# A change to a kernel

A Trainium2 kernel in raw Bass. Each change is traced through the code before it is run; then its result is given, and at the end why.

## The inputs

The reference program's inputs, by name, type and shape:

~~~text
x: float32 [4, 512, 128]
ctx_1024: float32 [4, 77, 128]
itok_BxS_0_1023: int32 [4, 512]
itok_BxS2_0_2047: int32 [4, 77]
mask_Bx1xSxS2_if1: int32 [4, 1, 512, 77]
L0_xattn_W_out: float32 [128, 128]
L0_xattn_b_out: float32 [128]
L0_ffn_W1: float32 [8, 128, 512]
L0_ffn_b1: float32 [8, 512]
L0_ffn_W2: float32 [8, 512, 128]
L0_ffn_b2: float32 [8, 128]
L0_ffn_Wr: float32 [128, 8]
L0_ffn_br: float32 [8]
L1_xattn_W_q: float32 [128, 128]
L1_xattn_b_q: float32 [128]
L1_xattn_W_k: float32 [128, 128]
L1_xattn_b_k: float32 [128]
L1_xattn_W_v: float32 [128, 128]
L1_xattn_b_v: float32 [128]
L1_ffn_router_w: float32 [128, 8]
L1_ffn_router_b: float32 [8]
L1_ffn_sw1: float32 [128, 256]
L1_ffn_sb1: float32 [256]
L1_ffn_sw2: float32 [256, 128]
L1_ffn_sb2: float32 [128]
L1_ffn_rw1: float32 [8, 128, 256]
L1_ffn_rb1: float32 [8, 256]
L1_ffn_rw2: float32 [8, 256, 128]
L1_ffn_rb2: float32 [8, 128]
L2_xattn_q1_w: float32 [128, 128]
L2_xattn_q2_w: float32 [128, 128]
L2_xattn_kv1_w: float32 [256, 128]
L2_xattn_kv2_w: float32 [256, 128]
L2_xattn_proj_w: float32 [128, 128]
L2_xattn_proj_b: float32 [128]
L2_xattn_norm_w: float32 [128]
L2_xattn_lambda_1: float32 [1, 16, 1, 1]
L2_xattn_lambda_2: float32 [1, 16, 1, 1]
L2_ffn_Wg: float32 [128, 8]
L2_ffn_bg: float32 [8]
L2_ffn_W1: float32 [8, 128, 512]
L2_ffn_b1: float32 [8, 512]
L2_ffn_W2: float32 [8, 512, 128]
L2_ffn_b2: float32 [8, 128]
L3_xattn_Wqkv: float32 [384, 128]
L3_xattn_Wout: float32 [128, 128]
L3_xattn_b_out: float32 [128]
L3_xattn_Wgate: float32 [128, 128]
L3_xattn_b_gate: float32 [128]
L3_xattn_gamma: float32 [128]
L3_xattn_beta: float32 [128]
L3_ffn_rms_weight: float32 [128]
L3_ffn_gate_w: float32 [8, 128]
L3_ffn_w1: float32 [8, 448, 128]
L3_ffn_w2: float32 [8, 128, 448]
L3_ffn_w3: float32 [8, 448, 128]
~~~

## The kernel

This version passes the check below. Parts that the changes do not touch are left out, as marked.

~~~python
from contextlib import ExitStack
import numpy as np
import concourse.bass as bass
from concourse import mybir
F32 = mybir.dt.float32
F32R = mybir.dt.float32r
I32 = mybir.dt.int32
U32 = mybir.dt.uint32
ALU = mybir.AluOpType
ACT = mybir.ActivationFunctionType
AX = mybir.AxisListType
P = 128
B, S, K, D = 4, 512, 77, 128
NT = B * S // P
TG = S // P
NG = NT // TG
H, HD = 16, D // 16
# ... lines 18 to 34 left out
TILES = 2 * B * S // SLOTS + E - 1
ROW = D + 1
# ... lines 37 to 61 left out
FFNS = {
# ... lines 63 to 67 left out
PACK = {"L2f": 4 * P + 4 * D + 4 + D, "L3f": 2 * 4 * 112 + 4 * D}
def build(nc, x_in, par_in, mask_in, w_in, out, sorted_x, sorted_y):
    ctx = ExitStack()
    def sb(name, shape, dt=F32):
        return ctx.enter_context(nc.sbuf_tensor(name, shape, dt))
    def under(name, widths, skip=()):
        with ExitStack() as freed:
            tensors = []
            for i, n in enumerate(widths):
                if i < len(skip) and skip[i]:
                    freed.enter_context(nc.sbuf_tensor(f"{name}_skip{i}", [P, skip[i]], F32))
                tensors.append(freed.enter_context(nc.sbuf_tensor(f"{name}{i}", [P, n], F32R)))
            return tensors
    def plain_sem(name):
        return ctx.enter_context(nc.semaphore(name))
    roles = {}
    class Signal:
        def __init__(self, role, total):
            sm, base = roles.get(role) or (ctx.enter_context(nc.semaphore(role)), 0)
            self.sem, self.base, self.total = sm, base, total
            roles[role] = (sm, base + total)
        def at(self, n):
            return self.base + n
    def sem(name, total=1):
        return Signal(name, total)
    with ctx:
        X = sb("X", [P, NT, D])
        q2_low = under("q2_low", [NT * P])[0]
        xn = sb("xn", [P, NT, D])
        x_low = under("x_low", [NT * P])[0]
        xnT = sb("xnT", [P, NT * P])
        x_up = under("x_up", [NT * P])[0]
        qa = sb("qa", [P, NT * P])
        q2_up = under("q2_up", [NT * P])[0]
# ... lines 102 to 107 left out
        regA = sb("regA", [P, 8192])
        kb_0 = under("kb_0", [4 * H * K], skip=[4096])[0]
        kb_2 = under("kb_2", [8 * H * K])[0]
        w_halves = under("w_halves", [4 * 512], skip=[4096 + 4 * H * K])[0]
        halves_3 = under("halves_3", [8 * 4 * 112], skip=[(2 * NT + 16) * ROW + 8 * D])[0]
        halves_2 = under("halves_2", [4 * 512], skip=[4 * PACK["L2f"]])[0]
# ... lines 114 to 120 stand in the diff
        k1T = sb("k1T", [P, B * K])
        k2T = sb("k2T", [P, B * K])
# ... lines 123 to 132 left out
        lam = sb("lam", [P, H])
# ... lines 134 to 173 left out
        PS = ctx.enter_context(nc.psum_tensor("PS", [P, 8, 512], F32))
        def pc(name, rows=P):
            at, n = COLUMN[name]
            return par[0:rows, at:at + n]
# ... lines 178 to 185 left out
        v_step = plain_sem("vector_step")
# ... lines 187 to 192 left out
            def one(self):
                self.n += 1
                return 1
# ... lines 196 to 241 left out
        def kv_stage(tag):
# ... lines 243 to 257 left out
            def bank(i):
                return i - 1 if tag == "L0x" else 6 + i % 2
# ... lines 260 to 316 left out
            def vector_keys(v, st):
                for i, w in enumerate(keysW):
# ... lines 319 to 323 left out
                    elif tag == "L2x":
                        nc.vector.tensor_copy((k1T, k2T)[i][:, :], src).then_inc(kv_read.sem, 1)
                    else:
                        nc.vector.tensor_tensor((k2T, k3T)[i][:, 0:B * K].rearrange("p (b k) -> p b k", b=B),
# ... lines 328 to 333 stand in the diff
            def vector_values(v, st):
                if tag == "L0x":
# ... lines 336 to 382 left out
                    v.wait_ge(kv_first["upper"].sem, kv_first["upper"].at(g + 1))
                    nc.vector.tensor_tensor(x_low[:, cols], xnT[:, cols], x_up[:, cols].bitcast(F32), ALU.subtract)\
                        .then_inc(kv_first["q_ready"].sem, 1)
                vector_blocks(v, st, (0, 1, 2))
            keys_ready = {"L0x": (kv_read, 1), "L1x": (kv_read, 1), "L2x": (kv_read, 2)}.get(tag)
            return dict(parts=parts, pool=pool_ctx if tag == "L3x" else None, tensor_start=tensor_start,
                        vector_start=vector_start, keysT=keysT, kT_ready=keys_ready or (kT_ready, 1),
                        all_read=(kv_read, total))
        def norm_stage(tag, x_ready, twice=False, post=None, before=None):
# ... lines 392 to 394 left out
            xT_psum = sem("xT_psum", NG)
# ... lines 396 to 401 left out
            def vector_functions(v, st):
                def statistics(g):
                    c = slice(TG * g, TG * g + TG)
                    for t in range(TG * g, TG * g + TG):
                        x_ready(v, t)
                        nc.vector.bn_stats(stats[:, t, :], X[:, t, :]).then_inc(v_step, st.one())
                    v.wait_ge(v_step, st.n)
                    for t in range(TG * g, TG * g + TG):
                        nc.vector.bn_aggr(mv[:, t, :], stats[:, t, :]).then_inc(v_step, st.one())
                    v.wait_ge(v_step, st.n)
                    if twice:
                        nc.vector.tensor_scalar(vare[:, 1, c], mv[:, c, 1], 1.0 + LN_EPS, LN_EPS * LN_EPS, ALU.mult, ALU.add)\
                            .then_inc(v_step, st.one())
                    nc.vector.tensor_scalar(vare[:, 0, c], mv[:, c, 1], LN_EPS, None, ALU.add).then_inc(v_step, st.one())
                    v.wait_ge(v_step, st.n)
                    v.sem_inc(var_ready.sem, 1)
                def apply(g):
                    v.wait_ge(rstd_ready.sem, rstd_ready.at(g + 1))
                    for t in range(TG * g, TG * g + TG):
                        dst = qa[:, t * D:t * D + D] if twice else xn[:, t, :]
                        r = rstd[:, 1 if twice else 0, t:t + 1]
                        nc.vector.tensor_scalar(dst, X[:, t, :], mv[:, t, 0:1], r, ALU.subtract, ALU.mult).then_inc(xn_ready.sem, 1)
                return statistics, apply
            def vector_tile(v, st, t):
                statistics, apply = vector_functions(v, st)
                if t % TG == TG - 1 and t < NT - 1:
# ... lines 428 to 437 stand in the diff
                    statistics(g)
                if g:
                    apply(g - 1)
            def vector(v, st):
                statistics, apply = vector_functions(v, st)
                if taken == NG:
                    return
                for g in range(taken, NG + 1):
                    if g < NG:
                        statistics(g)
                    if g > taken:
                        apply(g - 1)
            def pool_group(p, g):
# ... lines 451 to 465 left out
            def transpose_group(pe, g):
                pe.wait_ge(xn_ready.sem, xn_ready.at(TG * (g + 1)))
                if g >= 2:
                    read = upper_ready or xT_ready
                    pe.wait_ge(read.sem, read.at(g - 1))
# ... lines 471 to 474 left out
                last.then_inc(xT_psum.sem, 1)
            def tensor(pe, route=None):
                for g in range(NG - 1 if before == "ffn" else 0, NG):
                    transpose_group(pe, g)
                    if route and g:
# ... lines 480 to 500 stand in the diff
            q_used = sem("q_rotated" if tag == "L3x" else "q_copied", n * NG)
# ... lines 502 to 539 stand in the diff
                    a.wait_ge(q_sum.sem, q_sum.at(g + 1))
                    nc.scalar.activation(x_up[:, c], qb[:, c], ACT.Copy).then_inc(q_up.sem, 1)
            def vector(v, st):
                def lower(g):
                    c = slice(g * 512, g * 512 + 512)
                    v.wait_ge(q_up.sem, q_up.at(g + 1))
                    nc.vector.tensor_tensor(x_low[:, c], qb[:, c], x_up[:, c].bitcast(F32), ALU.subtract)\
                        .then_inc(q_ready.sem, 1)
                for g in range(NG):
                    c = slice(g * 512, g * 512 + 512)
                    v.wait_ge(q_psum.sem, q_psum.at(2 * g + 1))
                    nc.vector.tensor_tensor(qa[:, c], PS[:, 4, :], pc("cos"), ALU.mult).then_inc(q_used.sem, 1)
                    v.wait_ge(q_psum.sem, q_psum.at(2 * g + 2))
                    nc.vector.tensor_tensor(qb[:, c], PS[:, 5, :], pc("sin"), ALU.mult).then_inc(q_used.sem, 1)
                    v.wait_ge(q_used.sem, q_used.at(2 * g + 2))
                    nc.vector.tensor_tensor(qb[:, c], qa[:, c], qb[:, c], ALU.add).then_inc(q_sum.sem, 1)
                    if g:
# ... lines 557 to 562 stand in the diff
            units = NT * sets
            q = [(x_up, x_low), (q2_up, q2_low)]
            scale = {"L0x": float(D) ** -0.5, "L2x": float(HD) ** -0.5, "L3x": 1.0}[tag]
            key_halves = halves_of[tag][:, 0:2 * sets * B * K].rearrange("p (s u n) -> p s u n", s=sets, u=2)
            kb_ready = sem("kb_ready", 2 * sets * B)
            scores_ready = sem("scores", units)
            scores_used = sem("scores_used", units)
            to_shift = sem("to_shift", 0 if sets == 2 else units)
            shifted = sem("shifted_2" if sets == 2 else "shifted", units)
# ... lines 572 to 580 left out
            x_done = sem("x_done", NT)
# ... lines 582 to 621 left out
            def after_unit(u):
                d = u - (sets - 1) - lag
                return d // sets if d >= 0 and d % sets == 0 else None
            def tensor(pe):
# ... lines 626 to 633 stand in the diff
                    for r in range(RG):
                        keys_up, keys_low = (kb[:, s, b % 2, i, HR * r:HR * r + HR, :] for i in range(2))
# ... lines 636 to 669 left out
                    nc.tensor.transpose(PS[:, 7, 0:P], (oc2 if tag == "L2x" else oc)[:, t % 2, :], ident)\
# ... lines 671 to 714 left out
            def vector(v, st):
# ... lines 716 to 775 left out
                def finish(t):
# ... lines 777 to 789 left out
                    nc.vector.tensor_tensor(gdiff[:, t % 2, :], att, xn[:, t, :], ALU.subtract).then_inc(v_step, st.one())
# ... lines 791 to 794 left out
                def gate_out(t):
# ... lines 796 to 798 left out
                    v.wait_ge(v_step, st.n)
# ... lines 800 to 810 stand in the diff
                    done = after_unit(u) if u < units + lag else None
                    if tag == "L3x" and u >= 2:
# ... lines 813 to 827 left out
                        after_nm["vector_tile"](v, st, final)
# ... lines 829 to 832 left out
            def scalar(a, st):
# ... lines 834 to 839 left out
                for u in range(units + lag + (tag == "L3x")):
# ... lines 841 to 845 left out
                    if u < units:
                        for i, blocks in enumerate(groups):
# ... lines 848 to 857 left out
                            if full < width:
                                rows = BLOCKS[-1][2]
                                nc.scalar.activation(hT[0:rows, u % 2, i, full:width], PS[0:rows, bank, full:width],
                                                     ACT.Copy).then_inc(pT_ready.sem, 1)
                    if u + 1 < units:
                        exps(u + 1)
            def spread_keys(p, b, s, i):
                if b >= 2:
                    p.wait_ge(scores_ready.sem, scores_ready.at(sets * TG * (b - 1)))
                keysT = key_halves[:, s, i, b * K:b * K + K].unsqueeze(1).to_broadcast([P, H, K])
# ... lines 868 to 874 stand in the diff
                    src, (up, low) = kv["keysT"][s], (key_halves[:, s, i, :] for i in range(2))
                    if tag == "L3x":
                        nc.gpsimd.tensor_scalar(low, src, float(HD) ** -0.5, None, ALU.mult).then_inc(p_step, st.one())
                        p.wait_ge(p_step, st.n)
                        src = low
                    nc.gpsimd.tensor_scalar(up.bitcast(F32R), src, 1.0, None, ALU.mult).then_inc(p_step, st.one())
# ... lines 881 to 889 stand in the diff
                    nc.gpsimd.tensor_tensor(score[:, u % 3, :, :], score[:, u % 3, :, :],
                                            mx[:, u % 3, :].unsqueeze(2).to_broadcast([P, H, K]), ALU.subtract)\
                        .then_inc(shifted.sem, 1)
                for t in range(NT):
# ... lines 894 to 909 left out
                    if tag == "L2x":
# ... lines 911 to 914 left out
                        nc.gpsimd.tensor_tensor(osr[:, t % 2:t % 2 + 1], oss[:, t % 2:t % 2 + 1], mhalf[:, 0:1],
# ... lines 916 to 922 stand in the diff
            exp_ready = sem("exp", B)
# ... lines 924 to 926 left out
            x_done = sem("x_done", NT)
            def tensor(pe):
                def scores(b):
                    pe.wait_ge(q_ready.sem, q_ready.at(b + 1))
# ... lines 931 to 937 left out
                read, n_read = kv["all_read"]
                pe.wait_ge(read.sem, read.at(n_read))
                scores(0)
# ... lines 941 to 946 stand in the diff
                    last.then_inc(pT_psum.sem, 1)
                    pe.wait_ge(pT_ready.sem, pT_ready.at(b + 1))
                    if b >= 2:
                        pe.wait_ge(x_done.sem, x_done.at(TG * (b - 1)))
# ... lines 951 to 954 left out
            def vector(v, st):
                def shift(b):
                    v.wait_ge(scores_ready.sem, scores_ready.at(b + 1))
                    ps = PS[:, b % 2, 0:TG * K].rearrange("p (j k) -> p j k", j=TG)
                    m = mx[:, b % 2, 0:TG]
                    nc.vector.tensor_reduce(m, ps, AX.X, ALU.max).then_inc(v_step, st.one())
                    v.wait_ge(v_step, st.n)
                    nc.vector.tensor_tensor(score[:, b % 2, 0:TG, :], ps, m.unsqueeze(2).to_broadcast([P, TG, K]),
                                            ALU.subtract).then_inc(shifted.sem, 1)
                shift(0)
                for b in range(B):
                    if b + 1 < B:
                        shift(b + 1)
                    v.wait_ge(exp_ready.sem, exp_ready.at(b + 1))
                    r = rec[:, b % 2, 0:TG]
                    nc.vector.tensor_reduce(r, score[:, b % 2, 0:TG, :], AX.X, ALU.add).then_inc(v_step, st.one())
                    v.wait_ge(v_step, st.n)
                    nc.vector.reciprocal(r, r).then_inc(v_step, st.one())
                    v.wait_ge(v_step, st.n)
                    v.wait_ge(o_psum.sem, o_psum.at(b + 1))
                    for j in range(TG):
                        t = TG * b + j
                        nc.vector.scalar_tensor_tensor(X[:, t, :], PS[:, 4 + b % 2, j * P:j * P + P], r[:, j:j + 1],
                                                       X[:, t, :], ALU.mult, ALU.add).then_inc(x_done.sem, 1)
                        after_nm["vector_tile"](v, st, t)
            def scalar(a, st):
                def exps(b):
                    a.wait_ge(shifted.sem, shifted.at(b + 1))
                    nc.scalar.activation(score[:, b % 2, 0:TG, :], score[:, b % 2, 0:TG, :], ACT.Exp,
                                         scale=float(D) ** -0.5).then_inc(exp_ready.sem, 1)
                exps(0)
                for b in range(B):
                    a.wait_ge(pT_psum.sem, pT_psum.at(b + 1))
                    nc.scalar.activation(hT[0:K, b % 2, 0, :], PS[0:K, 2 + b % 2, :], ACT.Copy).then_inc(pT_ready.sem, 1)
                    if b + 1 < B:
                        exps(b + 1)
# ... lines 991 to 1019 left out
                        nc.tensor.matmul(PS[:, 7, i * P:i * P + P], pc("before"), oh, start=True, stop=True)
# ... lines 1021 to 1041 left out
            def scalar(a, st):
                a.wait_ge(e_in.sem, e_in.at(1))
                nc.scalar.activation(rt[:, 1, :, :], rt[:, 1, :, :], ACT.Exp).then_inc(e_out.sem, 1)
# ... lines 1045 to 1182 left out
        def sparse_route(tag, x_ready):
# ... lines 1184 to 1232 left out
                nc.tensor.matmul(place, pc("before"), onehots[:, :, t0:t1, :], start=True, stop=False)
# ... lines 1234 to 1238 left out
                    nc.tensor.matmul(within, pc("before"), onehots[:, :, t0:t1, :], start=True, stop=False)
# ... lines 1240 to 1247 left out
            def statistics(v, st, g):
                c = slice(TG * g, TG * g + TG)
                for t in range(TG * g, TG * g + TG):
                    x_ready(v, t)
                    nc.vector.bn_stats(stats[:, t, :], X[:, t, :]).then_inc(v_step, st.one())
                v.wait_ge(v_step, st.n)
                for t in range(TG * g, TG * g + TG):
                    nc.vector.bn_aggr(mv[:, t, :], stats[:, t, :]).then_inc(v_step, st.one())
                v.wait_ge(v_step, st.n)
                if tag == "L3f":
                    nc.vector.tensor_scalar(vare[:, 1, c], mv[:, c, 1], 1.0 + RMS_EPS, LN_EPS * RMS_EPS, ALU.mult, ALU.add)\
                        .then_inc(v_step, st.one())
                nc.vector.tensor_scalar(vare[:, 0, c], mv[:, c, 1], LN_EPS, None, ALU.add).then_inc(v_step, st.one())
                v.wait_ge(v_step, st.n)
                v.sem_inc(var_ready.sem, 1)
            def apply(v, st, g):
                v.wait_ge(rstd_ready.sem, rstd_ready.at(g + 1))
                for t in range(TG * g, TG * g + TG):
                    nc.vector.tensor_scalar(rows[:, 0, t, 0:D], X[:, t, :], mv[:, t, 0:1], rstd[:, 1 if tag == "L3f" else 0, t:t + 1],
                                            ALU.subtract, ALU.mult).then_inc(rows_ready.sem, 1)
# ... lines 1268 to 1340 left out
                    nc.vector.tensor_copy(ids, pc("row_ids").rearrange("p (a t) -> p a t", a=2)).then_inc(ids_ready.sem, 1)
# ... lines 1342 to 1460 left out
            return dict(logits_group=logits_group, ranks_unit=ranks_unit, rows_read=rows_read, logits_read=logits_read,
                        ranks_read=ranks_read, tensor_rows=tensor_rows, tensor_logits=tensor_logits, tensor_ranks=tensor_ranks,
# ... lines 1463 to 1469 stand in the diff
                if f:
# ... lines 1471 to 1475 left out
            halves = (halves_3 if gated else halves_2)[:, :].rearrange("p (b m u h) -> p b m u h", b=2, m=mats, u=2)
            x_slots, y_slots, pack_slots, y_back = tile_rows[tag], tile_out[tag], packs[tag], returned[tag]
            y_bank, x_bank = (6, 7) if gated else (4, 3)
            per_pack = [len(range(i, TILES, 4)) for i in range(4)]
# ... lines 1480 to 1482 left out
            y_scattered = [sem(f"y_scattered{i}", 32 * per_pack[i]) for i in range(4)]
            y_back_loaded = [sem(f"y_back_loaded{g}", 32) for g in range(NG)]
# ... lines 1485 to 1492 left out
            h_ready = sem("tile_h_gated" if gated else "tile_h", TILES * chunks)
# ... lines 1494 to 1496 left out
            x_done = sem("moe_x_done", NT)
# ... lines 1498 to 1501 left out
                return pack_slots[0:rows, i % 4, mats * hid:mats * hid + chunks * D].rearrange("p (c d) -> p c d", c=chunks)
# ... lines 1503 to 1508 stand in the diff
                    if i >= 4:
                        sp.wait_ge(y_ready.sem, y_ready.at(i - 3))
                    sp.dma_start(pack_slots[:, i % 4, :], w_in[tag][0][:, bass.ds(experts[i], 1), :].rearrange("p o c -> p (o c)"))\
                        .then_inc(pack_loaded[i % 4].sem, 16)
                def load_rows(i):
                    if i >= 8:
                        sp.wait_ge(y_scattered[i % 4].sem, y_scattered[i % 4].at(32 * (i // 4 - 1)))
# ... lines 1516 to 1539 left out
                    if i + 2 < TILES:
                        load_rows(i + 2)
# ... lines 1542 to 1551 stand in the diff
                    if i:
                        pe.wait_ge(xT_low.sem, xT_low.at(i))
                    for j in range(2):
                        last = nc.tensor.transpose(PS[:, x_bank, j * P:j * P + P], x_slots[:, i % 8, j, 0:D], ident)
                    last.then_inc(xT_psum.sem, 1)
# ... lines 1557 to 1595 left out
            def scalar(a, st):
# ... lines 1597 to 1628 left out
                for i in range(TILES):
# ... lines 1630 to 1635 left out
                    if gated:
                        a.wait_ge(y_psum.sem, y_psum.at(i + 1))
                        if i >= 4:
# ... lines 1639 to 1644 stand in the diff
                    for t in range(TG * g, TG * g + TG):
                        nc.scalar.activation(y_back[:, 1, t, :], y_back[:, 1, t, :], ACT.Copy, scale=gate[:, 1, t:t + 1])\
# ... lines 1647 to 1709 left out
            def pool(p, st):
                def lower_weights(i):
                    if gated:
                        p.wait_ge(w_up_ready.sem, w_up_ready.at(i + 1))
                        nc.gpsimd.tensor_tensor(halves[:, i % 2, 0, 1, :], firsts(i)[0], halves[:, i % 2, 0, 0, :].bitcast(F32),
                                                ALU.subtract).then_inc(w_low[0].sem, 1)
                lower_weights(0)
                lower_weights(1)
                for i in range(TILES):
# ... lines 1719 to 1721 left out
                    for j in range(2):
                        at = x_slots[:, i % 8, j, D:D + 1].bitcast(U32)
                        nc.gpsimd.indirect_dma_start(sorted_y, bass.IndirectOffsetOnAxis(ap=at, axis=0), y_slots[:, i % 4, j, :], None,
# ... lines 1725 to 1730 stand in the diff
        def ffn_stage(tag, nm, ro, kv=None, after_nm=None):
            kv_parts = kv["parts"] if kv else {}
# ... lines 1733 to 1736 left out
            upper_ready, logits_read, x_first = nm["upper_ready"], ro["logits"], ro["x_first"]
            c = FFNS[tag]
            n_e, chunks, rows, gated = c["experts"], c["chunks"], c["rows"], c["gated"]
            w1, w3, w2 = views(tag)
            steps = n_e * NG
            h_psum = sem("h_psum", steps * chunks)
            h_ready = sem("h_gated" if gated else "h", steps * chunks)
# ... lines 1744 to 1747 left out
            y_used = sem("y_used", TG * steps)
            if gated:
                s_ready = sem("silu", steps * chunks)
            def tensor(pe):
# ... lines 1752 to 1786 left out
                pe.wait_ge(upper_ready.sem, upper_ready.at(NG))
                hidden(0)
                ro["tensor_counts"](pe)
                for n in range(steps):
                    if n + 1 < steps:
                        hidden(n + 1)
                    output(n)
# ... lines 1794 to 1801 stand in the diff
                ro["scalar"](a, st)
                for i in range(steps * chunks):
                    n, k = i // chunks, i % chunks
                    if n == 3 and k == 0:
                        ro["scalar_b2"](a, st)
                    if k == 0:
                        kv_part("scalar", n, a, st)
                    a.wait_ge(h_psum.sem, h_psum.at(i + 1))
                    if gated:
                        if i >= 2:
                            a.wait_ge(h_ready.sem, h_ready.at(i - 1))
                        nc.scalar.activation(gact[0:rows, i % 2, :], PS[0:rows, i % 2, :], c["act"]).then_inc(s_ready.sem, 1)
                    else:
                        if k == 0 and n >= 2:
                            a.wait_ge(y_psum.sem, y_psum.at(n - 1))
                        col = (n // NG) * chunks + k
                        nc.scalar.activation(hT[:, n % 2, k, :], PS[:, i % 4, :], c["act"],
                                             bias=pc(f"{tag}_b1")[:, col:col + 1]).then_inc(h_ready.sem, 1)
            def vector(v, st):
# ... lines 1821 to 1839 left out
                for n in range(steps):
# ... lines 1841 to 1848 left out
                    for j in range(TG):
                        t = TG * g + j
                        if n >= NG:
                            v.wait_ge(y_used.sem, y_used.at(TG * (n - NG) + j + 1))
                        nc.vector.scalar_tensor_tensor(X[:, t, :], PS[:, 4 + n % 2, j * P:j * P + P],
                                                       wts[:, t, e:e + 1], X[:, t, :], ALU.mult, ALU.add)\
# ... lines 1855 to 1861 stand in the diff
                    p.wait_ge(h_psum.sem, h_psum.at(chunks * NG * (e - 1)))
                ws = [w1, w3] if gated else [w1]
                for m, w in enumerate(ws):
                    nc.gpsimd.tensor_copy(halves[:, e % 2, m, 0, :], w[:, e, :]).then_inc(p_step, st.one())
                p.wait_ge(p_step, st.n)
                for m, w in enumerate(ws):
                    ins = nc.gpsimd.tensor_tensor(halves[:, e % 2, m, 1, :], w[:, e, :],
                                                  halves[:, e % 2, m, 0, :].bitcast(F32), ALU.subtract)
                    ins.then_inc(*((w_split.sem, 1) if w is ws[-1] else (p_step, st.one())))
                p.wait_ge(p_step, st.n)
            def pool_early(p, st):
                split_weights(p, st, 0)
            def pool(p, st):
                for g in range(NG):
                    p.wait_ge(upper_ready.sem, upper_ready.at(g + 1))
                    p.wait_ge(logits_read.sem, logits_read.at(g + 1))
                    cols = slice(g * 512, g * 512 + 512)
                    nc.gpsimd.tensor_tensor(x_low[:, cols], xnT[:, cols], upper[:, cols].bitcast(F32), ALU.subtract)\
                        .then_inc(x_split.sem, 1)
                for e in range(1, n_e):
# ... lines 1882 to 1888 stand in the diff
            nc.vector.memset(vaug[:, :, H:H + 1, 0:HD], 0.0).then_inc(v_step, st.one())
# ... lines 1890 to 1904 left out
        stages.append(dict(vector=constants_vector, pool=constants_pool))
# ... lines 1906 to 1910 left out
        stages.append(dict(tensor=tensor_start))
        def after(sm, base=0):
# ... lines 1913 to 1915 left out
        def add(st):
            stages.append({k: st.get(k) for k in ("tensor", "vector", "scalar", "pool")})
            return st
# ... lines 1919 to 1921 left out
        for layer in range(4):
            tag = f"L{layer}x"
            next_norm = {}
            if layer == 0:
                kv = kv_stage(tag)
                nm = add(norm_stage(tag, x_ready))
                kv_first.update(upper=nm["upper_ready"], q_ready=sem("x_lower", NG))
# ... lines 1929 to 1931 left out
                add(dict(pool=at["pool_keys"]))
                add(at)
            else:
# ... lines 1935 to 1952 stand in the diff
            x_dones.append(at["x_done"])
            x_ready = after(at["x_done"])
# ... lines 1955 to 1960 stand in the diff
                ff = ffn_stage(tag, nm, route_stage(tag, nm["ready"]), kv, norm_after_ffn)
# ... lines 1962 to 1968 stand in the diff
            x_ready = after(ff["x_done"], ff["base"])
        final = sem("x_final", NT)
# ... lines 1971 to 2001 left out
    scale = n_out / n_in
    inv = 1.0 / scale
    kernel_scale = max(inv, 1.0)
    at = (np.arange(n_out, dtype=np.float64) + 0.5) * inv - 0.5
# ... lines 2006 to 2011 left out
def tables():
    pos = np.arange(128, dtype=np.float64)
    dist = np.abs(pos[None, :] - pos[:, None])
    bias = np.exp(-dist * 0.1) - dist * 0.05
# ... lines 2016 to 2026 left out
    wrap = np.arange(K + P)[None, :] % K == np.arange(K)[:, None]
    before = np.arange(P)[:, None] < np.arange(P)[None, :]
    return dict(ident=np.eye(P), heads=heads, headsc=heads * float(HD) ** -0.5, hmask=hmask, wrap=wrap, before=before, ones=np.ones((P, P)), cos=cos, sin=sin, tbias=tb,
# ... lines 2030 to 2036 stand in the diff
    import concourse.bacc as bacc
    from concourse.bass_utils import run_bass_kernel_spmd
    a = {k: np.asarray(v) for k, v in inp.items()}
# ... lines 2040 to 2055 left out
        L1x_bq=col(a["L1_xattn_b_q"]), L1x_bk=col(a["L1_xattn_b_k"]), L1x_bv=row(a["L1_xattn_b_v"]),
# ... lines 2057 to 2068 left out
    for name, (at, n) in COLUMN.items():
# ... lines 2070 to 2078 left out
        at = 0
# ... lines 2080 to 2098 left out
    for f, ws in w.items():
# ... lines 2100 to 2105 left out
    sorted_y = nc.dram_tensor("sorted_y", (2 * B * S, D), F32).ap()
# ... lines 2107 to 2111 left out
~~~

## The check

Each version is built for the chip and then run in the instruction-level simulator with its race detector on. The run must end, and the outputs must be finite and agree with the reference within bounds. A version can fail by a data race, a semaphore race, a deadlock, NaN or inf, wrong values, a read of memory that it has not written, or a refusal by the build. The simulator fills memory that was never written with NaN and refuses most reads of bytes that still belong to an earlier tile.

## Change 1, to the kernel above

~~~diff
--- before.py
+++ after.py
@@ -114,7 +114,7 @@
         regB = sb("regB", [P, 11264])
         kb_of = {tag: kb[:, :].rearrange("p (s b u h k) -> p s b u h k", b=2, u=2, h=H, k=K)
                  for tag, kb in (("L0x", kb_0), ("L2x", kb_2), ("L3x", kb_3))}
-        halves_of = {"L0x": regB[:, NT * K:4096], "L2x": regB[:, 8 * H * K:], "L3x": regA[:, 4 * H * K:]}
+        halves_of = {"L0x": regB[:, NT * K:4096], "L2x": regA[:, 2 * NT * ROW:], "L3x": regB[:, 4 * PACK["L2f"] + 4 * 512:]}
         vaug = sb("vaug", [K, B, H + 1, VW])
         vblk = sb("vblk", [P, B, NHM * VW])
         vfull = sb("vfull", [P, B, H * VW])
@@ -328,6 +328,11 @@
                                                 src.rearrange("p (b k) -> p b k", b=B),
                                                 pc(("cos", "sin")[i])[:, 0:K].unsqueeze(1).to_broadcast([P, B, K]),
                                                 ALU.mult).then_inc(kv_read.sem, 1)
+                if tag == "L2x":
+                    nc.vector.tensor_tensor(lam[:, :], pc("L2x_lam1"), pc("L2x_lam2"), ALU.subtract).then_inc(v_step, st.one())
+                    v.wait_ge(v_step, st.n)
+                    nc.vector.tensor_scalar(lam[:, :], lam[:, :], 0.1, None, ALU.add).then_inc(v_step, st.one())
+                    v.wait_ge(v_step, st.n)
                 if tag == "L3x":
                     v.wait_ge(kv_read.sem, kv_read.at(first_k + 2))
                     nc.vector.tensor_tensor(k2T[:, :], k2T[:, :], k3T[:, 0:B * K], ALU.add).then_inc(kT_ready.sem, 1)
@@ -428,10 +433,6 @@
                     statistics(t // TG)
                 if t % TG == 0 and t:
                     apply(t // TG - 1)
-            def vector_group(v, st, g):
-                statistics, apply = vector_functions(v, st)
-                statistics(g)
-                apply(g)
             def vector_staggered(v, st, g):
                 statistics, apply = vector_functions(v, st)
                 if g < NG:
@@ -480,21 +481,23 @@
                         route(pe, g - 1)
                 if route:
                     route(pe, NG - 1)
+            def scalar_group(a, g):
+                a.wait_ge(xT_psum.sem, xT_psum.at(g + 1))
+                cols = slice(g * 512, g * 512 + 512)
+                scale, bias = post or (1.0, 0.0)
+                nc.scalar.activation(xnT[:, cols], PS[:, bank + g % 2, :], ACT.Identity, scale=scale,
+                                     bias=bias).then_inc(xT_ready.sem, 1)
+                if upper is not None:
+                    nc.scalar.activation(upper[:, cols], PS[:, bank + g % 2, :], ACT.Identity,
+                                         scale=scale, bias=bias).then_inc(upper_ready.sem, 1)
             def scalar(a, st):
                 for g in range(NG):
-                    a.wait_ge(xT_psum.sem, xT_psum.at(g + 1))
-                    cols = slice(g * 512, g * 512 + 512)
-                    scale, bias = post or (1.0, 0.0)
-                    nc.scalar.activation(xnT[:, cols], PS[:, bank + g % 2, :], ACT.Identity, scale=scale,
-                                         bias=bias).then_inc(xT_ready.sem, 1)
-                    if upper is not None:
-                        nc.scalar.activation(upper[:, cols], PS[:, bank + g % 2, :], ACT.Identity,
-                                             scale=scale, bias=bias).then_inc(upper_ready.sem, 1)
-            return dict(vector=vector, pool=pool, tensor=tensor, scalar=scalar, ready=xT_ready, upper_ready=upper_ready, xn_ready=xn_ready,
-                        vector_tile=vector_tile, vector_group=vector_group, vector_staggered=vector_staggered, pool_group=pool_group,
+                    scalar_group(a, g)
+            return dict(scalar_group=scalar_group, vector=vector, pool=pool, tensor=tensor, scalar=scalar, ready=xT_ready, upper_ready=upper_ready, xn_ready=xn_ready,
+                        vector_tile=vector_tile, vector_staggered=vector_staggered, pool_group=pool_group,
                         plain_ready=plain_ready,
                         transpose_group=transpose_group)
-        def proj_stage(tag, xT_ready):
+        def proj_stage(tag, xT_ready, ff):
             ws = {"L1x": ["L1x_wq"], "L2x": ["L2x_q1", "L2x_q2"], "L3x": ["L3x_q", "L3x_qr"]}[tag]
             n = len(ws)
             q_psum = sem("q_psum", n * NG)
@@ -502,38 +505,45 @@
             q_up = sem("q_upper", {"L1x": 0, "L2x": 2 * NG, "L3x": NG}[tag])
             q_sum = sem("q_sum", NG if tag == "L3x" else 0)
             q_ready = sem("q_ready", NG if tag == "L3x" else 0)
+            def bank(i):
+                return {"L1x": 2 + i % 2, "L2x": (0 if i < 4 else 4) + i % 2, "L3x": 4 + i % 2}[tag]
+            def tensor_group(pe, g):
+                pe.wait_ge(xT_ready.sem, xT_ready.at(g + 1))
+                for s in range(n):
+                    i = n * g + s
+                    if i == 0 and tag != "L3x":
+                        read, n_read = ff["hidden_read"]
+                        pe.wait_ge(read.sem, read.at(n_read))
+                    if i == 4 and tag == "L2x":
+                        read, n_read = ff["sums_read"]
+                        pe.wait_ge(read.sem, read.at(n_read))
+                    elif i >= 2:
+                        pe.wait_ge(q_used.sem, q_used.at(i - 1))
+                    nc.tensor.matmul(PS[:, bank(i), :], pc(ws[s]), xnT[:, g * 512:g * 512 + 512],
+                                     start=True, stop=True).then_inc(q_psum.sem, 1)
             def tensor(pe):
                 for g in range(NG):
-                    pe.wait_ge(xT_ready.sem, xT_ready.at(g + 1))
-                    for s in range(n):
-                        i = n * g + s
-                        if i >= 2:
-                            pe.wait_ge(q_used.sem, q_used.at(i - 1))
-                        nc.tensor.matmul(PS[:, 4 + i % 2, :], pc(ws[s]), xnT[:, g * 512:g * 512 + 512],
-                                         start=True, stop=True).then_inc(q_psum.sem, 1)
+                    tensor_group(pe, g)
             if tag == "L1x":
-                def scalar(a, st):
-                    for i in range(NG):
-                        a.wait_ge(q_psum.sem, q_psum.at(i + 1))
-                        nc.scalar.activation(qa[:, i * 512:i * 512 + 512], PS[:, 4 + i % 2, :], ACT.Identity,
-                                             bias=pc("L1x_bq")).then_inc(q_used.sem, 1)
-                return dict(tensor=tensor, scalar=scalar, ready=q_used, per=n)
+                def scalar_group(a, g):
+                    a.wait_ge(q_psum.sem, q_psum.at(g + 1))
+                    nc.scalar.activation(qa[:, g * 512:g * 512 + 512], PS[:, bank(g), :], ACT.Identity,
+                                         bias=pc("L1x_bq")).then_inc(q_used.sem, 1)
+                return dict(tensor_group=tensor_group, scalar_group=scalar_group, vector_group=None, ready=q_used, per=n)
             if tag == "L2x":
-                def scalar(a, st):
-                    for i in range(2 * NG):
-                        g, s = i // 2, i % 2
-                        a.wait_ge(q_psum.sem, q_psum.at(i + 1))
-                        nc.scalar.activation((x_up, q2_up)[s][:, g * 512:g * 512 + 512], PS[:, 4 + i % 2, :], ACT.Copy)\
+                def scalar_group(a, g):
+                    for s in range(2):
+                        a.wait_ge(q_psum.sem, q_psum.at(2 * g + s + 1))
+                        nc.scalar.activation((x_up, q2_up)[s][:, g * 512:g * 512 + 512], PS[:, bank(2 * g + s), :], ACT.Copy)\
                             .then_inc(q_up.sem, 1)
-                def vector(v, st):
-                    for i in range(2 * NG):
-                        g, s = i // 2, i % 2
+                def vector_group(v, g):
+                    for s in range(2):
                         c = slice(g * 512, g * 512 + 512)
-                        v.wait_ge(q_up.sem, q_up.at(i + 1))
+                        v.wait_ge(q_up.sem, q_up.at(2 * g + s + 1))
                         v.wait_ge(q_psum.sem, q_psum.at(2 * g + 2))
-                        nc.vector.tensor_tensor((x_low, q2_low)[s][:, c], PS[:, 4 + i % 2, :],
+                        nc.vector.tensor_tensor((x_low, q2_low)[s][:, c], PS[:, bank(2 * g + s), :],
                                                 (x_up, q2_up)[s][:, c].bitcast(F32), ALU.subtract).then_inc(q_used.sem, 1)
-                return dict(tensor=tensor, scalar=scalar, vector=vector, ready=q_used, per=2)
+                return dict(tensor_group=tensor_group, scalar_group=scalar_group, vector_group=vector_group, ready=q_used, per=2)
             def scalar(a, st):
                 for g in range(NG):
                     c = slice(g * 512, g * 512 + 512)
@@ -557,6 +567,26 @@
                         lower(g - 1)
                 lower(NG - 1)
             return dict(tensor=tensor, scalar=scalar, vector=vector, ready=q_ready, per=1)
+        def projections_tensor(pe, nm, pj):
+            pj["tensor_group"](pe, 0)
+            nm["transpose_group"](pe, 2)
+            pj["tensor_group"](pe, 1)
+            nm["transpose_group"](pe, 3)
+            pj["tensor_group"](pe, 2)
+            pj["tensor_group"](pe, 3)
+        def projections_scalar(a, nm, pj):
+            nm["scalar_group"](a, 0)
+            for g in range(1, NG):
+                nm["scalar_group"](a, g)
+                pj["scalar_group"](a, g - 1)
+            pj["scalar_group"](a, NG - 1)
+        def projections_vector(v, st, nm, pj):
+            if pj["vector_group"]:
+                pj["vector_group"](v, 0)
+            nm["vector_staggered"](v, st, NG)
+            if pj["vector_group"]:
+                for g in range(1, NG):
+                    pj["vector_group"](v, g)
         def attention_stage(tag, q_ready, q_per, kv, after_nm, route=None, plain_ready=None):
             kb = kb_of[tag]
             sets = 2 if tag == "L2x" else 1
@@ -626,8 +656,8 @@
                 def scores(u):
                     t, s = tile_of(u), u % sets
                     b = t // TG
-                    pe.wait_ge(q_ready.sem, q_ready.at(q_per * (b + 1)))
-                    pe.wait_ge(kb_ready.sem, kb_ready.at(2 * (sets * b + s + 1)))
+                    pe.wait_ge(q_ready.sem, q_ready.at(max(q_per * (b + 1), 4 if tag == "L2x" else 0)))
+                    pe.wait_ge(kb_ready.sem, kb_ready.at(2 * sets * (b + 1) if b == 0 else 2 * (sets * b + s + 1)))
                     if u:
                         pe.wait_ge(scores_used.sem, scores_used.at(u))
                     (up, low), c = q[s], slice(t * P, t * P + P)
@@ -800,11 +830,6 @@
                     v.wait_ge(residual.sem, residual.at(t + 1))
                     nc.vector.scalar_tensor_tensor(X[:, t, :], d, 0.5, X[:, t, :], ALU.mult, ALU.add)\
                         .then_inc(x_done.sem, 1)
-                if tag == "L2x":
-                    nc.vector.tensor_tensor(lam[:, :], pc("L2x_lam1"), pc("L2x_lam2"), ALU.subtract).then_inc(v_step, st.one())
-                    v.wait_ge(v_step, st.n)
-                    nc.vector.tensor_scalar(lam[:, :], lam[:, :], 0.1, None, ALU.add).then_inc(v_step, st.one())
-                    v.wait_ge(v_step, st.n)
                 maxima(0)
                 maxima(1)
                 for u in range(units + lag + (tag == "L3x")):
@@ -868,7 +893,7 @@
                 nc.gpsimd.tensor_tensor(kb[:, s, b % 2, i, :, :], keysT,
                                         pc("heads").unsqueeze(2).to_broadcast([P, H, K]), ALU.mult)\
                     .then_inc(kb_ready.sem, 1)
-            def pool_keys(p, st):
+            def pool_key_halves(p, st):
                 keys, n_keys = kv["kT_ready"]
                 p.wait_ge(keys.sem, keys.at(n_keys))
                 for s in range(sets):
@@ -881,9 +906,13 @@
                     p.wait_ge(p_step, st.n)
                     nc.gpsimd.tensor_tensor(low, src, up, ALU.subtract).then_inc(p_step, st.one())
                 p.wait_ge(p_step, st.n)
+            def pool_first_keys(p, i):
                 for s in range(sets):
-                    for i in range(2):
-                        spread_keys(p, 0, s, i)
+                    spread_keys(p, 0, s, i)
+            def pool_keys(p, st):
+                pool_key_halves(p, st)
+                for i in range(2):
+                    pool_first_keys(p, i)
             def pool(p, st):
                 def shift(u):
                     p.wait_ge(to_shift.sem, to_shift.at(u + 1))
@@ -916,7 +945,7 @@
                                                 ALU.pow).then_inc(rms_ready.sem, 1)
                     if route:
                         route["pool_tile"](p, st, t)
-            return dict(tensor=tensor, vector=vector, scalar=scalar, pool=pool, pool_keys=pool_keys, x_done=x_done)
+            return dict(tensor=tensor, vector=vector, scalar=scalar, pool=pool, pool_keys=pool_keys, pool_key_halves=pool_key_halves, pool_first_keys=pool_first_keys, x_done=x_done)
         def single_stage(tag, q_ready, kv, after_nm):
             scores_ready = sem("scores", B)
             shifted = sem("shifted", B)
@@ -941,6 +970,8 @@
                 for b in range(B):
                     if b + 1 < B:
                         scores(b + 1)
+                    if b == 0:
+                        pe.wait_ge(q_ready.sem, q_ready.at(B))
                     pe.wait_ge(exp_ready.sem, exp_ready.at(b + 1))
                     for j in range(TG):
                         last = nc.tensor.transpose(PS[0:K, 2 + b % 2, j * P:j * P + P], score[:, b % 2, j, :], ident)
@@ -1463,7 +1494,7 @@
                         scalar_rows=scalar_rows, vector_middle=vector_middle, vector_end=vector_end,
                         pool_tile=pool_tile, late=dict(tensor=late_tensor, scalar=late_scalar, vector=late_vector, pool=late_pool),
                         empties_ready=empties_ready, tiles_ready=tiles_ready, gates_ready=gates_ready, scattered=scattered, emptied=emptied)
-        def sparse_stage(tag, ro, kv=None, after_nm=None):
+        def sparse_stage(tag, ro, kv=None, after_nm=None, keys=None):
             kv_parts = kv["parts"] if kv else {}
             def kv_part(engine, step, *args):
                 f = kv_parts.get(engine, {}).get(step)
@@ -1503,6 +1534,8 @@
             def biases(i):
                 at = mats * hid + chunks * D
                 return pack_slots[:, i % 4, at:at + chunks], pack_slots[:, i % 4, at + chunks:at + chunks + D]
+            def y_rows(i, g):
+                return sorted_y[i * NT * P:(i + 1) * NT * P, :].rearrange("(p t) d -> p t d", t=NT)[:, TG * g:TG * g + TG, :]
             def sync(sp):
                 SPE = mybir.EngineType.SP
                 def load_pack(i):
@@ -1542,10 +1575,7 @@
                 for i in range(4):
                     sp.wait_ge(y_scattered[i].sem, y_scattered[i].at(32 * per_pack[i]))
                 for g in range(NG):
-                    for i in range(2):
-                        r = (i * NT + TG * g) * P
-                        sp.dma_start(y_back[:, i, TG * g:TG * g + TG, :],
-                                     sorted_y[r:r + TG * P, :].rearrange("(t p) d -> p t d", p=P)).then_inc(y_back_loaded[g].sem, 16)
+                    sp.dma_start(y_back[:, 0, TG * g:TG * g + TG, :], y_rows(0, g)).then_inc(y_back_loaded[g].sem, 16)
             def tensor(pe):
                 def turn(i):
                     pe.wait_ge(x_slot_loaded[i % 8].sem, x_slot_loaded[i % 8].at(16 * (i // 8 + 1)))
@@ -1639,6 +1669,10 @@
                             a.wait_ge(y_scattered[i % 4].sem, y_scattered[i % 4].at(32 * (i // 4)))
                         nc.scalar.activation(y_slots[:, i % 4, :, :], PS[:, y_bank, 0:2 * D].rearrange("p (j d) -> p j d", j=2), ACT.Copy)\
                             .then_inc(y_ready.sem, 1)
+                for i in range(4):
+                    a.wait_ge(y_scattered[i].sem, y_scattered[i].at(32 * per_pack[i]))
+                for g in range(NG):
+                    nc.scalar.dma_start(y_back[:, 1, TG * g:TG * g + TG, :], y_rows(1, g)).then_inc(y_back_loaded[g].sem, 16)
                 a.wait_ge(ro["gates_ready"].sem, ro["gates_ready"].at(1))
                 for g in range(NG):
                     a.wait_ge(y_back_loaded[g].sem, y_back_loaded[g].at(32))
@@ -1725,6 +1759,10 @@
                                                      bounds_check=2 * B * S - 1, oob_is_err=False).then_inc(y_scattered[i % 4].sem, 16)
                     if i == 6 and kv and kv["pool"]:
                         kv["pool"](p, st)
+                    if i == 15 and kv:
+                        keys["halves"](p, st)
+                    if i in (17, 19) and kv:
+                        keys["spread"](p, (i - 17) // 2)
                 for i in range(4):
                     p.wait_ge(y_scattered[i].sem, y_scattered[i].at(32 * per_pack[i]))
             return dict(tensor=tensor, vector=vector, scalar=scalar, pool=pool, sync=sync, x_done=x_done, base=0)
@@ -1794,8 +1832,10 @@
                     if n == 1:
                         ro["tensor_b2"](pe)
                     kv_part("tensor", n, pe)
-                    if after_nm and n - (steps - NG) >= 1:
-                        after_nm["transpose_group"](pe, n - (steps - NG) - 1)
+                    if after_nm and n - (steps - NG) >= 2:
+                        after_nm["transpose_group"](pe, n - (steps - NG) - 2)
+                if after_nm:
+                    after_nm["tensor_end"](pe)
             def scalar(a, st):
                 if tag == "L0f":
                     a.wait_ge(par_in_2, 16)
@@ -1855,7 +1895,7 @@
                             .then_inc(y_used.sem, 1)
                     kv_part("vector", n, v, st)
                     if after_nm and n >= steps - NG:
-                        after_nm["vector_group"](v, st, g)
+                        after_nm["vector_staggered"](v, st, g)
             def split_weights(p, st, e):
                 p.wait_ge(w_loaded[tag][w_third(tag, e)], 48 if gated else 32)
                 if e >= 2:
@@ -1882,7 +1922,8 @@
                     split_weights(p, st, e)
                     if e == 3 and kv and kv["pool"]:
                         kv["pool"](p, st)
-            return dict(tensor=tensor, vector=vector, scalar=scalar, pool=pool, pool_early=pool_early, x_done=y_used, base=TG * NG * (n_e - 1))
+            return dict(tensor=tensor, vector=vector, scalar=scalar, pool=pool, pool_early=pool_early, x_done=y_used, base=TG * NG * (n_e - 1),
+                        hidden_read=(h_ready, steps * chunks), sums_read=(y_used, TG * steps))
         stages = []
         def constants_vector(v, st):
             nc.vector.memset(vaug[:, :, :, HD:VW], 1.0).then_inc(v_step, st.one())
@@ -1935,18 +1976,21 @@
                 nm = norm_stage(tag, x_ready, layer == 3,
                                 (pc("L3x_gamma"), pc("L3x_beta")) if layer == 3 else None, before="ffn")
                 norm_after_ffn.update(nm)
-                keys = {}
+                pj = proj_stage(tag, nm["ready"], ff)
+                if layer == 2:
+                    add(dict(pool=lambda p, st, k=keys: k["whole"](p, st)))
                 if layer == 3:
-                    add(dict(pool=lambda p, st, k=keys: k["pool"](p, st)))
-                add(nm)
-                pj = add(proj_stage(tag, nm["ready"]))
-                if layer == 2:
-                    add(dict(pool=lambda p, st, k=keys: k["pool"](p, st)))
+                    add(nm)
+                    add(pj)
+                else:
+                    norm_after_ffn["tensor_end"] = lambda pe, nm=nm, pj=pj: projections_tensor(pe, nm, pj)
+                    add(dict(scalar=lambda a, st, nm=nm, pj=pj: projections_scalar(a, nm, pj),
+                             vector=lambda v, st, nm=nm, pj=pj: projections_vector(v, st, nm, pj), pool=nm["pool"]))
                 if layer >= 2:
                     route_x = {}
                     route = sparse_route(f"L{layer}f", lambda v, t, r=route_x: r["ready"](v, t))
                     at = add(attention_stage(tag, pj["ready"], pj["per"], kv, next_norm, route, nm["plain_ready"]))
-                    keys["pool"] = at["pool_keys"]
+                    keys.update(whole=at["pool_keys"], halves=at["pool_key_halves"], spread=at["pool_first_keys"])
                     route_x["ready"] = after(at["x_done"])
                 else:
                     at = add(single_stage(tag, pj["ready"], kv, next_norm))
@@ -1955,6 +1999,7 @@
             tag = f"L{layer}f"
             kv = kv_stage(f"L{layer + 1}x") if layer < 3 else None
             norm_after_ffn = {} if layer < 3 else None
+            keys = {}
             if layer < 2:
                 nm = norm_stage(tag, x_ready, before="attention")
                 next_norm.update(nm)
@@ -1962,7 +2007,7 @@
                 add(dict(pool=ff["pool_early"]))
                 add({k: nm[k] for k in ("vector", "scalar", "pool")})
             else:
-                ff = sparse_stage(tag, route, kv, norm_after_ffn)
+                ff = sparse_stage(tag, route, kv, norm_after_ffn, keys)
                 add(route["late"])
                 sparse_syncs.append(ff["sync"])
             add(ff)
@@ -2030,7 +2075,7 @@
                 iota=np.tile(np.arange(E), (P, 1)), thresholds=np.tile(SLOTS * np.arange(E), (P, E)),
                 earlier=np.tile((np.arange(E)[None, :] < np.arange(E + 1)[:, None]).reshape(1, -1), (P, 1)),
                 tile_number=np.tile(np.arange(TILES), (P, 1)), region_start=np.tile(REGION * np.arange(E), (P, 1)),
-                row_ids=np.arange(2 * NT)[None, :] * P + np.arange(P)[:, None])
+                row_ids=np.arange(2 * NT)[None, :] // NT * NT * P + np.arange(2 * NT)[None, :] % NT + NT * np.arange(P)[:, None])
 def rotated_rows(w):
     return np.concatenate([w.reshape(H, 2, HD // 2, D)[:, 1:2], w.reshape(H, 2, HD // 2, D)[:, 0:1]], axis=1).reshape(D, D)
 def kernel(**inp):
~~~

### Trace

1. Diff by hunk.
- `halves_of`: L2x moves from regB[9856:] to regA[4128:], L3x from regA[4928:] to regB[6672:].
- `lam` moves into `vector_keys` of L2x, on `v_step`.
- Norm stage: `vector_group` goes, `scalar_group` is split out.
- `proj_stage`: takes `ff`; banks 2/3 (L1x), 0/1 then 4/5 (L2x); per-group functions.
- `projections_*`: interleave norm and projections.
- Attention `scores`: wait values change. `pool_keys` is split in two.
- `single_stage`: extra `q_ready.at(B)` wait.
- `sparse_stage`: `y_rows` layout, half of the `y_back` loads on the scalar queue, key work at tiles 15, 17, 19.
- `ffn_stage`: transposes one step later, `tensor_end`, `vector_staggered`, `hidden_read`, `sums_read`.
- Stage list: `keys` wiring, L2x keys before the norm's pool work. `row_ids` is renumbered.

2. Dictionary wiring. `keys = {}` is made after each attention. Layer 2's lambda binds layer 1's object, later filled by `keys.update`. Layer 2's L2f receives a fresh object that layer 3 fills. Only L2f has both `kv` and sparse form, so `keys["halves"]` exists when called. `tensor_end` is set for layers 1 and 2, which are exactly those after dense FFNs. `ff["hidden_read"]` is skipped for L3x by `tag != "L3x"`.

3. Tensor order at the end of a dense FFN. Step steps-2 transposes group 0, steps-1 group 1, then projections 0, transpose 2, projections 1, transpose 3, projections 2 and 3. Vector applies group 0 at g=1, group 1 at g=2, group 2 at g=3, and group 3 in `vector_staggered(v, st, NG)`. Does L2x vector group 0, placed before apply(3), block? It needs `q_up` 1, 2 and `q_psum` 2. Scalar gives the `q_up` counts 1 and 2 after norm groups 0 and 1, whose transposes precede, each only once its own `q_psum` count, 1 or 2, has come from tensor. Transpose 2 needs read count 1 and transpose 3 needs 2, both available. No cycle appears.

4. L2x banks. i=0..3 use 0,1,0,1 and i=4..7 use 4,5,4,5. i=0 waits all `h_ready`, so hidden banks are read. i=2 waits q_used 1 and i=3 waits 2. i=4 takes the `sums_read` branch and skips q_used; bank 4 has no earlier q, and the FFN's sums are all read. i=5 waits 4, i=6 waits 5 (i=4 read), i=7 waits 6. Vector increments `q_used` only after `q_up`, so scalar's read is included.

5. Could attention overwrite a projection bank? `max(q_per * (b + 1), 4)` turns b=0's wait from 2 into 4, covering i=0..3 in banks 0 and 1. Later products depend on vector's maxima, queued after all of its projection reads in 4 and 5. The bank list of attention is left out.

6. L1x banks 2,3: i=2 waits q_used 1, i=3 waits 2. `single_stage` transposes into 2 and 3, and `pe.wait_ge(q_ready.sem, q_ready.at(B))` gives 4 reads first. Scores use 0 and 1, whose hidden reads were waited for at i=0.

7. Overlays. `x_low` lies on xnT, `x_up` on qa, `q2_low` on xn. Vector group g writes `x_low` columns g after `q_psum` 2g+2, when both matmuls have read xnT. xn group g was transposed earlier in tensor order. Scalar reaches `x_up` after every FFN `h_psum`, so no hidden matmul still reads it.

8. Key counts. b=0 now requires 2*sets: 4 for L2x, 2 for L3x. The new order of spreads is i outer, s inner, so the full batch is needed, and it is waited for. From b=1 the old order and count remain.

9. L2x keys before the norm's pool work: this loses the wait on the norm's statistics, which stood for the end of L1f. The last pool wait is `h_psum.at(chunks * NG * (e - 1))`, so late experts are still running. What do the writes hit? kb_2 batch 0 covers regB 0..2464 and 4928..7392 (each set is 4928 wide). w_halves begins at 4096+4928=9024, untouched. Batch 1 reaches 9856 but comes in attention, after the norm's pool.

10. L1f's own weights: `views` is left out. If ordered w1, w2, then w1 (nine experts of 256) fills 0..2304, read only by `split_weights`, which ended before. w2 fills 2304..4608, so 2464 touches only expert 0, long used. The old halves at 9856 would have hit a late expert's part of `w_halves`; the new place is regA 4128..5360. The printed lines show no reader there during L1f; the layout remains inferred.

11. regA 4128 during L2x: 2*NT*ROW = 32*129 = 4128 is where the route's row copies end, if they start regA. Row slots beyond would be loaded only in L2f, after the last attention tile supplied its rows.

12. L3x keys inside L2f. Packs fill 4*1156=4624, halves_2 ends at 6672, key halves need 2*4*77=616, ending 7288 of 11264. Are the first spreads overwritten by `y_back`? The earlier version wrote the same batch-0 kb_3 right after the scatters, with no wait on `y_back` readers, so `y_back` was not there. Whether it covers regB 6672 is left out. With 256 slots per tile and E=8, TILES is 23, so tile 19 exists.

13. `y_rows`: row = i*2048 + p*16 + t. `row_ids`: column a*16+t gives a*2048 + t + 16p. Equal. Shapes are [128, 4, 128] on both sides. Each group's semaphore gets 16 from SP and 16 from ACT and is waited for at 32. The Trainium skill's DMA page says only a full count proves landing, and 32 is the full count of both. Scalar waits for all `y_scattered` totals before its loads, so every write to sorted_y has landed.

14. `lam`: own buffer, both operations separated by `v_step` waits, operands [P, H] as before. Its parameters were awaited by scalar in L0f, and vector follows scalar's results through L1f.

15. Pool queue: does L2x's key wait stall the staggered vector? It needs `kv_read` 2, made by the kv parts. Their step numbers are left out; within a step `kv_part` precedes the norm call. Pool at tile 15 waits for `kT_ready`, likewise from a vector part.

16. Forecast: no printed line yields a failure. The riskiest access is the early L2x key write into regB and regA while L1f ends. The `h_psum` wait in the last `split_weights` and the moved `halves_of` line appear to close it. The left-out layouts keep doubt for a data race. A pass is expected.

Verdict before the run: it passes the check (chance of passing: 73 in 100).

### Result

The version passed the check. It also gave the right result on a Trainium2 chip.

## Why change 1 passed

A near version failed with a data race:

~~~text
RaceCondition: Single-core race (core 0)
WRITE(x_low0) without proper synchronization with prior op READ(xnT) which is PE instruction #2197, but this WRITE is only synchronized with PE instructions through #2196.
Prior Instruction I-4374 :  PE Matmult out=[dt.float32@PS_set+512:[[4096, 128], [1, 512]]] in=[dt.float32@xnT_set:[[2048, 128], [1, 512]], dt.float32@par_set+2442:[[6226, 128], [1, 128]]] start_tensor_calc=True stop_tensor_calc=True tile_size=(128, 128) tile_position=(0, 0)  update:S[q_psum]++1
[cut]
~~~

From that version to this one:

~~~diff
--- before.py
+++ after.py
@@ -541,4 +541,5 @@
                         c = slice(g * 512, g * 512 + 512)
                         v.wait_ge(q_up.sem, q_up.at(2 * g + s + 1))
+                        v.wait_ge(q_psum.sem, q_psum.at(2 * g + 2))
                         nc.vector.tensor_tensor((x_low, q2_low)[s][:, c], PS[:, bank(2 * g + s), :],
                                                 (x_up, q2_up)[s][:, c].bitcast(F32), ALU.subtract).then_inc(q_used.sem, 1)
~~~

The most fragile spot is the L2x `vector_group`. `x_low` is made by `under` just before `xnT`, so it lies on xnT's bytes. For each group, two matmuls read the same 512 columns of `xnT`, and vector then writes `x_low` over them.

For s = 0 the wait `q_up.at(2 * g + s + 1)` proves only that scalar copied the first product, so only matmul 2g+1 is known to be finished. The line `v.wait_ge(q_psum.sem, q_psum.at(2 * g + 2))` holds the write until the second matmul has completed as well.

The near version lacks exactly this line. Its message names WRITE(x_low0) against I-4374, a matmul that reads `xnT` from column 0 and writes PS+512, which is bank 1. That is `bank(1)`: g = 0, s = 1. The write was synchronized through PE #2196, but the reader is PE #2197, one later.

The rule, that vector's write over aliased bytes needs a wait that covers PE's last read of them, comes from the message and the code. It agrees with the Trainium skill's overview, where engines run in parallel and order only through semaphores. The kernel before the change had the same wait, and the rewrite into groups kept it. This version also gave the right result on the chip.

The trace in hindsight. The forecast was right. Step 7 decided it: it puts `x_low` on `xnT` and closes the write with q_psum 2g+2. Step 16 ranked the early L2x key write as riskier, and no run shows that one failing. 

Steps 9, 10 and 11 rest partly on left-out layouts: which FFN uses `w_halves`, the order of w1 and w2, and where the rows start. Step 12 assumes 256 slots and E = 8, and infers where `y_back` lies. It does not test the earlier kb_3 write at tiles 17 and 19 against the tile slots; kb_3's declaration is left out. Step 5 leaves attention's banks open. The pass settles that none of these accesses failed in the checked run, but not the guessed addresses themselves.

To carry over. When projection loops are regrouped and an output is laid over its input, check that the first write over each group waits for the last matmul reading that group, not only for the matmul whose product it consumes.
